# A change to a kernel

A Trainium2 kernel in raw Bass. Each change is traced through the code before it is run; then its result is given, and at the end why.

## The inputs

From the reference program:

~~~python
kernel_name = 'mk_gnn_resnorm_d1_gnn_r8_4a25e2'
_drawn_inputs = setup_inputs
def setup_inputs(seed: int=0):
    np.random.seed(seed)
    _w = jnp.asarray
    def _rec_inputs():
        import jax
        import jax.numpy as jnp
        _gk = jax.random.key(seed)
        x = -0.0005121 + 1.001 * jax.random.normal(jax.random.fold_in(_gk, 1), (12500, 64), jnp.float32)
        src = jax.random.randint(jax.random.fold_in(_gk, 2), (400000,), 0, 12500, jnp.int32)
        dst = jnp.minimum((12500 * jax.random.uniform(jax.random.fold_in(_gk, 3), (400000,)) ** 2.0).astype(jnp.int32), 99999)
        _o = jnp.argsort(dst, stable=True)
        src = src[_o]
        dst = dst[_o]
        edge_attr_64 = -8.16379e-05 + 0.999858 * jax.random.normal(jax.random.fold_in(_gk, 12), (400000, 64), jnp.float32)
        return (x, src, dst, edge_attr_64)
    x, src, dst, edge_attr_64 = _rec_inputs()
    def _L0_gnn_setup():
        import jax, jax.numpy as jnp
        import numpy as np
        N_NODES = 6250
        N_EDGES = 200000
        HID = 64
        key = jax.random.key(seed)
        ks = jax.random.split(key, 8)
        node_feat = jax.random.normal(ks[0], (N_NODES, HID), dtype=jnp.float32)
        edge_feat = jax.random.normal(ks[1], (N_EDGES, HID), dtype=jnp.float32)
        src = jax.random.randint(ks[2], (N_EDGES,), 0, N_NODES, dtype=jnp.int32)
        dst = jax.random.randint(ks[3], (N_EDGES,), 0, N_NODES, dtype=jnp.int32)
        s1 = 1.0 / np.sqrt(HID)
        s2 = 1.0 / np.sqrt(2 * HID)
        W1 = jax.random.uniform(ks[4], (HID, 2 * HID), jnp.float32, -s1, s1)
        b1 = jax.random.uniform(ks[5], (2 * HID,), jnp.float32, -s1, s1)
        W2 = jax.random.uniform(ks[6], (2 * HID, HID), jnp.float32, -s2, s2)
        b2 = jax.random.uniform(ks[7], (HID,), jnp.float32, -s2, s2)
        return {'node_feat': node_feat, 'edge_feat': edge_feat, 'src': src, 'dst': dst, 'W1': W1, 'b1': b1, 'W2': W2, 'b2': b2}
    _L0_gnn_all = _L0_gnn_setup()
    _L0_gnn_in = {k: v for k, v in _L0_gnn_all.items() if k in ('W1', 'b1', 'W2', 'b2')}
    del _L0_gnn_all
    return {'x': x, 'src': src, 'dst': dst, 'edge_attr_64': edge_attr_64, 'L0_gnn_W1': _L0_gnn_in['W1'], 'L0_gnn_b1': _L0_gnn_in['b1'], 'L0_gnn_W2': _L0_gnn_in['W2'], 'L0_gnn_b2': _L0_gnn_in['b2']}
def setup_inputs(seed=0):
    import zlib
    import numpy as np
    out = dict(_drawn_inputs(seed))
    spreads = {}
    factors = {'L0_gnn_b1': 3.143}
    for name, (base, spread) in spreads.items():
        noise = np.random.default_rng([zlib.crc32(name.encode()), seed]).standard_normal(out[name].shape)
        drawn = base * np.exp(spread * noise) if base else spread * noise
        out[name] = jnp.asarray(drawn.astype(out[name].dtype))
    for name, factor in factors.items():
        out[name] = (out[name] * factor).astype(out[name].dtype)
    return out
~~~

## The kernel

This version passes the check below. Parts that the changes do not touch are left out, as marked.

~~~python
import math
import numpy as np
from collections import namedtuple
from contextlib import ExitStack
import concourse.bass as bass
from concourse import mybir
P = 128
LN_EPS = 1e-5
PARTS = 3
TOP = 256
CROWS = 84
FINE = 16
RARE = 1e-7
Unit = namedtuple("Unit", "first width nodes block row passes")
Slot = namedtuple("Slot", "group col n width key_cols pieces")
Piece = namedtuple("Piece", "unit at cols opens closes")
def rare_above(mean, cap):
    if mean >= cap:
        return False
    term, total, k = math.exp(-mean + (cap + 1) * math.log(mean) - math.lgamma(cap + 2)), 0.0, cap + 1
    while term > 1e-30:
        total, k = total + term, k + 1
        term *= mean / k
    return total <= RARE
def plan(n_nodes, n_edges, counted, hi):
    before = lambda n: n_edges * math.sqrt(min(n, n_nodes) / n_nodes)
# ... lines 27 to 30 left out
    def runs(n, w):
        d, t = before(n + w) - before(n), 1
        while not rare_above(d, P * t - (FINE - 1)):
            t += 1
        return t
# ... lines 36 to 77 left out
def within(value, top):
    return value if isinstance(value, int) else value.with_bounds(min_val=0, max_val=top)
def timeline(units, slots, groups, gathered, counted):
    cost = [x.n * (195 + 92 * x.width) + 500 for x in slots]
    S, total = len(slots), sum(cost)
    FIRST, LAST = 90.0, 36.0 + 6.6 * gathered + 1.4 * groups
# ... lines 84 to 99 left out
    for place, (_, kind, i) in enumerate(jobs):
# ... lines 101 to 105 left out
def build(nc, x, src, dst, edge_attr, w1, b1, w2, b2, out):
    f32, i32, i16, bf16 = mybir.dt.float32, mybir.dt.int32, mybir.dt.int16, mybir.dt.bfloat16
    f16 = mybir.dt.float16
    ALU, ACT, AX = mybir.AluOpType, mybir.ActivationFunctionType, mybir.AxisListType
    N, D = x.shape
    E = src.shape[0]
    HID = w1.shape[1]
    TILES = 5
    CHUNK = P * TILES
    NCH = E // CHUNK
    ROWS = NCH // TILES
    ROW = TILES * CHUNK
    RT = TILES * TILES
    CCH = CROWS * TILES
    GCH = NCH - CCH
    COUNTED = CCH * CHUNK
    assert NCH * CHUNK == E and ROWS * TILES == NCH and ROWS <= P
    SHIFT = 6
    WIN = 1 << SHIFT
    NWIN = -(-N // WIN)
    width_of = lambda kind, i: WIN
    HI = -(-N // P)
    LOG_P = P.bit_length() - 1
    FH = 8
    FN = FH * P
    FB = N // FN
    FREST = HI - FB * FH
    LAST = N - (HI - 1) * P
    AGG = max(HI * P, N + WIN)
    assert FB % 2 == 0 and FREST == 2 and FREST * P <= 512
    FINES = ROW // FINE
    CFINE = CROWS * FINES
    UNITS, SLOTS, WINDOWS, RANGES = plan(N, E, COUNTED, HI)
    NU, NS, GROUPS = len(UNITS), len(SLOTS), len(RANGES)
    BLOCKS = UNITS[-1].block + 1
    assert UNITS[-1].first + UNITS[-1].nodes <= N and BLOCKS >= 4 and GROUPS <= P
    SPAN = max(b - a for a, b in RANGES)
    REC = 3 * FINE
    RUN = P // FINE
    PAD = max(0, max(RANGES[r // P][1] + RUN * j + RUN for r, (_, _, j) in enumerate(WINDOWS)) - CFINE)
    assert PAD <= 5 * P
    DENSE = [u for u, x in enumerate(UNITS) if max(x.passes) * P > TOP]
    LIST = GROUPS * P
    BLOCK_UNITS = [[u for u, x in enumerate(UNITS) if x.block == b] for b in range(BLOCKS)]
    BLOCK_ROWS = [sum(UNITS[u].nodes for u in us) for us in BLOCK_UNITS]
    BLOCK_NODE = [UNITS[us[0]].first for us in BLOCK_UNITS]
    UNIT_END = {p.unit: s for s, x in enumerate(SLOTS) for p in x.pieces if p.closes}
    BLOCK_END = [UNIT_END[us[-1]] for us in BLOCK_UNITS]
    PIECES = [(s, k) for s, x in enumerate(SLOTS) for k in range(len(x.pieces))]
    SLOT_PIECES = [sum(len(x.pieces) for x in SLOTS[:s + 1]) for s in range(NS)]
    UNIT_PIECES = {SLOTS[s].pieces[k].unit: n + 1 for n, (s, k) in enumerate(PIECES)}
    BANKS = 3
    GROUP_FIRST = [next(s for s, x in enumerate(SLOTS) if x.group == g) for g in range(GROUPS)]
    GROUP_LAST = [max(s for s, x in enumerate(SLOTS) if x.group == g) for g in range(GROUPS)]
    GATHERS_AT, JOBS_AT = timeline(UNITS, SLOTS, GROUPS, GCH, CCH)
    PLACE = {(kind, i): place for jobs in JOBS_AT for place, kind, i in jobs}
    at_slots = lambda pairs: {s: [g for t, g in pairs if t == s] for s in {t for t, _ in pairs}}
    EARLY_GROUPS = 2
    later = range(EARLY_GROUPS, GROUPS)
    SEARCH_LOAD = at_slots([(max(0, GROUP_FIRST[g] - 18), g) for g in later])
    SEARCH = at_slots([(max(0, GROUP_FIRST[g] - 11), g) for g in later])
    SUBTRACT = at_slots([(max(0, GROUP_FIRST[g] - 5), g) for g in later])
    TURN_TABLE = at_slots([(max(0, GROUP_FIRST[g] - 6), g) for g in later])
    MULTIPLY, TURN_SUMS, ADD_SUMS = {}, {}, {}
# ... lines 170 to 174 left out
        to = min(s0 + n + 2, NS)
# ... lines 176 to 179 left out
    XC = PARTS * D + 1
    LAG = 2
    OSLOTS = 4
    RING = 3
    TABLES = 3
    GSLOTS, XSLOTS, CSLOTS = 8, 5, 6
# ... lines 186 to 191 left out
    record_dram = nc.dram_tensor("edge_records", (CFINE + PAD, REC), i16, kind="Internal").ap()
    most_dram = nc.dram_tensor("fine_most", (CFINE,), i16, kind="Internal").ap()
    chunk_dram = nc.dram_tensor("chunk_rows", (2, NCH), i32, kind="Internal").ap()
    with ExitStack() as ctx:
        def sb(name, shape, dt=f32):
            return ctx.enter_context(nc.sbuf_tensor(name, shape, dt))
        def sem(name):
            return ctx.enter_context(nc.semaphore(name))
# ... lines 200 to 215 left out
        cmsg = sb("cmsg", [P, CSLOTS * TILES * D])
        gmsg = sb("gmsg", [P, GSLOTS * TILES * D])
        xmsg = sb("xmsg", [P, XSLOTS * TILES * D])
        onehot = [sb(f"onehot{s}", [P, TILES * WIN]) for s in range(OSLOTS)]
# ... lines 220 to 261 left out
        XH = HI // 2
# ... lines 263 to 274 left out
        counted_ps = ctx.enter_context(nc.psum_tensor("counted_ps", [P, 2048], f32))
# ... lines 276 to 280 left out
        chunk_ps = [ctx.enter_context(nc.psum_tensor(f"chunk_ps{k}", [P, 512], f32)) for k in range(2)]
        sums_ps = ctx.enter_context(nc.psum_tensor("sums_ps", [P, 512], f32))
        turn_ps = ctx.enter_context(nc.psum_tensor("turn_ps", [P, 512], f32))
# ... lines 284 to 291 left out
        taken = {n: sem(f"taken_{n}") for n in ("idx", "rel")}
        most_out, records_out, chunk_out_done, chunk_rows_in = (sem("most_out"), sem("records_out"), sem("chunk_out_done"),
                                                                sem("chunk_rows_in"))
        x_pad, x_ones = sem("x_pad"), sem("x_ones")
        parted = [[sem(f"parted{h}_{k}") for k in range(PARTS)] for h in range(2)]
        rest = [sem("rest0"), sem("rest1")]
        b2_parted, b2_rest = sem("b2_parted"), sem("b2_rest")
        agg_zeroed, degrees_zeroed = sem("agg_zeroed"), sem("degrees_zeroed")
        most_in = [sem("most_in0"), sem("most_in1")]
        searched, run_ready = sem("searched"), sem("run_ready")
        records_in = [sem("records_in0"), sem("records_in1")]
        keys_ready, tables_turned, tables_copied = sem("keys_ready"), sem("tables_turned"), sem("tables_copied")
        slot_made, piece_used, iotas_set = sem("slot_made"), sem("piece_used"), sem("iotas_set")
        unit_kept, unit_checked = sem("unit_kept"), sem("unit_checked")
        block_summed, sums_copied, sums_turned = sem("block_summed"), sem("sums_copied"), sem("sums_turned")
        cin = [sem(f"cin{s}") for s in range(CSLOTS)]
        gin = [sem(f"gin{s}") for s in range(GSLOTS)]
        gathered = [sem(f"gathered{s}") for s in range(XSLOTS)]
        mixed = sem("mixed")
        marked, summed, added = sem("marked"), sem("summed"), sem("added")
        signs_made, signs_summed, redo_step, redo_known = (sem("signs_made"), sem("signs_summed"), sem("redo_step"),
                                                           sem("redo_known"))
        redo_in, redo_gathered, redo_marked = sem("redo_in"), sem("redo_gathered"), sem("redo_marked")
        redo_summed, redo_added = sem("redo_summed"), sem("redo_added")
        redo_done, redo_iota = sem("redo_done"), sem("redo_iota")
        x_res_in = [sem("x_res_in0"), sem("x_res_in1")]
        (hid_summed, hid_ready, y_summed, res_ready, tot_ready, cen_ready, sq_ready, var_ready, std_ready, rstd_ready,
         out_ready) = (sem(n) for n in ("hid_summed", "hid_ready", "y_summed", "res_ready", "tot_ready", "cen_ready",
                                        "sq_ready", "var_ready", "std_ready", "rstd_ready", "out_ready"))
        stored = [sem("stored0"), sem("stored1")]
        block = ctx.enter_context(nc.Block())
        in_chunk = lambda a: a.rearrange("t (s p j) -> t s j p", s=TILES, j=TILES)
        TURNED = {"idx": (in_chunk(src_f), [count_ps[0][:, 0:512], count_ps[0][:, 512:1024]], 4),
                  "rel": (in_chunk(rel), [count_ps[1][:, 0:512], count_ps[1][:, 512:1024]], 4)}
        def turns(name):
            _, banks, per = TURNED[name]
            for g, k in enumerate(range(0, RT, per)):
                n = min(per, RT - k)
                yield k, n, banks[g % 2][:, 0:n * ROWS].rearrange("p (k t) -> p k t", k=n)
        NTURNS = {name: len(list(turns(name))) for name in TURNED}
        ADDED = {}
        half_of = lambda key: key[1] % 2 if key[0] == "chunk" else 0
        for s in range(NS + 1):
            for place, _, _ in JOBS_AT[s]:
                if place >= LAG:
                    ADDED["chunk", place - LAG] = len(ADDED) + 1
            if s == NS:
                for place in range(NCH - LAG, NCH):
                    ADDED["chunk", place] = len(ADDED) + 1
            for b in ADD_SUMS.get(s, []):
                ADDED["block", b] = len(ADDED) + 1
        ALL_ADDED = len(ADDED)
        assert ALL_ADDED == NCH + BLOCKS
# ... lines 345 to 347 left out
        LISTS = 0
        runs_of = []
        for r, (b, w, j) in enumerate(WINDOWS):
            if j == 0:
                t = 1
                while r + t < len(WINDOWS) and WINDOWS[r + t][2] == t:
                    t += 1
                if runs_of and runs_of[-1][2:] == (w, t):
# ... lines 356 to 358 left out
        NLISTS = 2 * len(runs_of) + 2
        CONSTS = 9
        @block.sync
        def _(sp):
            sp.dma_start(src_i, src_v).then_inc(src_in, 16)
            sp.dma_start(dst_i, dst_v).then_inc(dst_in, 16)
            def load_gathered(k):
                s = k % GSLOTS
                sp.dma_start(gmsg[:, s * TILES * D:(s + 1) * TILES * D], edge_v[CCH + k]).then_inc(gin[s], 16)
            def load_counted(i):
                s = i % CSLOTS
                sp.dma_start(cmsg[:, s * TILES * D:(s + 1) * TILES * D], edge_v[i]).then_inc(cin[s], 16)
            def load_most(g):
                a, b = RANGES[g]
                if g >= 2:
                    sp.wait_ge(searched, g - 1)
                sp.dma_start(most_b[g % 2][:, 0:b - a],
                             most_dram[a:b].rearrange("(o n) -> o n", o=1).broadcast_to([P, b - a])).then_inc(most_in[g % 2], 16)
# ... lines 377 to 379 left out
            for k, of in enumerate((node_list, run_list)):
                sp.dma_start(list_i[k], of.rearrange("o (g p) -> o g p", g=GROUPS)).then_inc(lists_moved, 16)
            sp.wait_ge(consts_made, 1)
            sp.dma_start(record_dram[CFINE:CFINE + PAD, :].rearrange("(a b) k -> a (b k)", b=1),
# ... lines 384 to 386 left out
            for half in range(2):
                sp.dma_start(w1_sb[half * D:(half + 1) * D, :], w1).then_inc(weights_in, 16)
            sp.dma_start(w2_sb[:, :], w2).then_inc(weights_in, 16)
            sp.dma_start(b1_sb[:, :], b1.rearrange("(h o) -> h o", o=1)).then_inc(weights_in, 16)
# ... lines 391 to 407 left out
            for s in range(NS + 1):
                for g in SEARCH_LOAD.get(s, []):
                    load_most(g)
                for place, kind, i in JOBS_AT[s]:
                    after = i + (GSLOTS if kind == "gather" else CSLOTS)
                    if after < (GCH if kind == "gather" else CCH):
                        sp.wait_ge(summed, place + 1)
                        if kind == "gather":
                            load_gathered(after)
# ... lines 417 to 421 left out
            with sp.If(0 < redo):
                for k, row in enumerate((extra_row, least_row)):
                    sp.dma_start(row, chunk_dram[k:k + 1, :]).then_inc(chunk_rows_in, 16)
                with sp.Fori(1, NCH + 1) as after:
                    c = (after - 1).with_bounds(min_val=0, max_val=NCH - 1)
                    sp.wait_ge(redo_done, after)
                    sp.dma_start(gmsg[:, 0:TILES * D], edge_v[c]).then_inc(redo_in, 16)
                    sp.dma_start(idx_redo[:, :], src_c[c]).then_inc(redo_in, 16)
            def load_x(b, k):
                sp.dma_start(x_res[k], x_v[:, bass.ds(within(b * FH, (FB - 1) * FH), FH), :]).then_inc(x_res_in[k], 16)
# ... lines 432 to 434 left out
            def store(b, k):
                sp.wait_ge(out_ready, b + 1)
                sp.dma_start(out_v[:, bass.ds(within(b * FH, (FB - 1) * FH), FH), :], outb[k]).then_inc(stored[k], 16)
# ... lines 438 to 453 left out
        def _(pool):
            nc.gpsimd.memset(pad_out, 1.0e7).then_inc(consts_made, 1)
            nc.gpsimd.memset(ident[:, :], 0.0).then_inc(idents_made, 1)
            pool.wait_ge(idents_made, 1)
            nc.gpsimd.affine_select(out=ident[:, :], in_=ident[:, :], compare_op=ALU.not_equal, fill=1.0, base=0,
                                    pattern=[[-1, P]], channel_multiplier=1).then_inc(idents_made, 1)
            def iota(to, pattern, base, done):
                nc.gpsimd.iota(to, pattern=pattern, base=base, channel_multiplier=0,
                               allow_small_or_imprecise_dtypes=True).then_inc(done, 1)
            for r, n, w, t in runs_of:
                iota(node_list[:, r:r + n * t], [[w, n], [0, t]], WINDOWS[r][0], lists_made)
                iota(run_list[:, r:r + n * t], [[0, n], [RUN, t]], 0, lists_made)
            used = len(WINDOWS)
            iota(node_list[:, used:LIST] if used < LIST else node_list[:, LIST - 1:LIST], [[0, max(1, LIST - used)]],
                 WINDOWS[-1][0], lists_made)
            iota(run_list[:, used:LIST] if used < LIST else run_list[:, LIST - 1:LIST], [[0, max(1, LIST - used)]],
                 RUN * WINDOWS[-1][2] if used == LIST else 0, lists_made)
            iota(iota_row[:, :], [[1, WIN]], 0, consts_made)
            iota(iota_key[:, :], [[1, 4 * HI]], 1, consts_made)
            iota(iota_lo[:, :], [[1, P]], 0, consts_made)
            nc.gpsimd.memset(ones_b[:, :], 1.0).then_inc(consts_made, 1)
            nc.gpsimd.memset(zeros_b[:, :], 0.0).then_inc(consts_made, 1)
            nc.gpsimd.memset(eps[:, :], LN_EPS).then_inc(consts_made, 1)
            nc.gpsimd.memset(less_top[:, :], -float(TOP)).then_inc(consts_made, 1)
            nc.gpsimd.memset(zero[:, :], 0.0).then_inc(consts_made, 1)
            nc.gpsimd.memset(ones_f[:, :], 1.0).then_inc(signs_made, 1)
            nc.gpsimd.memset(signs[:, :], 0.0).then_inc(signs_made, 1)
            nc.gpsimd.memset(degrees[:, :], 0.0).then_inc(degrees_zeroed, 1)
            pool.wait_ge(lists_moved, 32)
            nc.gpsimd.memset(x_all[:, (HI - 1) * D:], 0.0).then_inc(x_pad, 1)
            def gather(k, j):
                t = k % XSLOTS
                if k >= XSLOTS and j == 0:
                    pool.wait_ge(mixed, k - XSLOTS + 1)
                at, of = t * TILES + j, k * TILES + j
                pool.indirect_dma_start(xmsg[:, at * D:(at + 1) * D], None, x,
                                        bass.IndirectOffsetOnAxis(ap=idx_t[:, of:of + 1], axis=0)
                                        ).then_inc(gathered[t], 16)
            def load_records(g):
                pool.wait_ge(run_ready, g + 1)
                pool.wait_ge(records_out, 32)
                if g >= 2:
                    pool.wait_ge(tables_turned, g - 1)
                pool.indirect_dma_start(records[g % 2][:, :], None, record_dram,
                                        bass.IndirectOffsetOnAxis(ap=run_at[g % 2][:, 0:1], axis=0)
                                        ).then_inc(records_in[g % 2], 16)
            pool.wait_ge(taken["idx"], NTURNS["idx"])
            for s in range(NS + 1):
                for g in SEARCH.get(s - 3, []):
                    load_records(g)
                for k, j in GATHERS_AT[s]:
                    gather(k, j)
                    if (k, j) == (2, 4):
                        for g in range(EARLY_GROUPS):
                            load_records(g)
            pool.wait_ge(redo_known, 1)
            redo = pool.value_load(redo_i[0:1, 0:1], min_val=0, max_val=1)
            with pool.If(0 < redo):
                nc.gpsimd.iota(win_start, pattern=[[WIN, NWIN]], base=0, channel_multiplier=0,
                               allow_small_or_imprecise_dtypes=True).then_inc(redo_iota, 1)
                with pool.Fori(32, 32 * NCH + 1, 32) as due:
                    pool.wait_ge(consts_made, CONSTS)
                    pool.wait_ge(redo_in, due)
                    for j in range(TILES):
                        pool.indirect_dma_start(gmsg[:, j * D:(j + 1) * D], None, x,
                                                bass.IndirectOffsetOnAxis(ap=idx_redo[:, j:j + 1], axis=0),
                                                compute_op=ALU.add).then_inc(redo_gathered, 16)
            def normalize(b, k, n=FH, first=False):
                pool.wait_ge(rstd_ready, b + 1)
                if not first:
                    pool.wait_ge(stored[k], b * 8 - 8 * k)
                nc.gpsimd.tensor_tensor(outb[k][:, 0:n, :], cen[k][:, 0:n, :],
                                        rstd[k][:, 0:n].unsqueeze(2).broadcast_to([P, n, D]),
                                        ALU.mult).then_inc(out_ready, 1)
            normalize(0, 0, first=True)
            normalize(1, 1, first=True)
            with pool.Fori(2, FB, 2) as b:
                normalize(b, 0)
                normalize(b + 1, 1)
            normalize(FB, 0, FREST)
        @block.scalar
        def _(act):
            act.wait_ge(src_in, 16)
            nc.scalar.copy(src_f, src_i).then_inc(src_copied, 1)
            def part(h, k):
                if k == 0:
                    act.wait_ge(x_in, 32)
                else:
                    act.wait_ge(rest[h], k)
                nc.scalar.copy(x_part(h, k),
                               x_half[h].rearrange("p (h f) -> p h f", h=XH)).then_inc(parted[h][k], 1)
# ... lines 545 to 552 left out
            def copy_tables(g):
                act.wait_ge(tables_turned, g + 1)
                if g >= TABLES:
                    act.wait_ge(slot_made, GROUP_LAST[g - TABLES] + 1)
                nc.scalar.activation(tables[g % TABLES][:, :, :], turn_ps[:, 0:2 * P].unsqueeze(2).broadcast_to([P, 2 * P, 2]),
                                     ACT.Relu, bias=zero[:, 0:1]).then_inc(tables_copied, 1)
# ... lines 559 to 565 left out
            def keep_unit(u):
# ... lines 567 to 577 left out
                to = counts[unit.block % 2][:, :].rearrange("p (h r) -> p h r", r=P)[:, :, unit.row:unit.row + unit.nodes]
                nc.scalar.copy(to, ps.rearrange("p (n h) -> p h n", h=HI)).then_inc(unit_kept, 1)
                if u in DENSE:
                    act.wait_ge(unit_kept, u + 1)
# ... lines 582 to 584 left out
            def copy_sums(b):
                n = BLOCK_ROWS[b]
                act.wait_ge(block_summed, b + 1)
                if b >= 1:
                    act.wait_ge(sums_turned, b)
                else:
                    act.wait_ge(degrees_zeroed, 1)
                nc.scalar.copy(degrees[0:n, b:b + 1], sums_ps[0:n, XC - 1:XC])
                nc.scalar.copy(sums[0:n, 0:XC - 1], sums_ps[0:n, 0:XC - 1]).then_inc(sums_copied, 1)
# ... lines 594 to 609 left out
            def relu(b, k, n=FH, first=False):
                act.wait_ge(hid_summed, b + 1)
                if not first:
                    act.wait_ge(y_summed, b - 1)
                nc.scalar.activation(hid[k][:, 0:n * P], count_ps[k][:, 0:n * P], ACT.Relu,
                                     bias=b1_sb[:, 0:1]).then_inc(hid_ready, 1)
            def square(b, k, n=FH):
                act.wait_ge(cen_ready, b + 1)
                nc.scalar.activation(sq[k][:, 0:n, :], cen[k][:, 0:n, :], ACT.Square).then_inc(sq_ready, 1)
            def root(b, k, n=FH):
                act.wait_ge(var_ready, b + 1)
                nc.scalar.activation(std[k][:, 0:n], var[k][:, 0:n], ACT.Sqrt, bias=eps[:, 0:1],
                                     scale=1.0 / D).then_inc(std_ready, 1)
# ... lines 623 to 637 left out
        def _(dve):
            chain = [0]
            def link(ins):
                chain[0] += 1
                ins.then_inc(step, 1)
                dve.wait_ge(step, chain[0])
# ... lines 644 to 646 left out
            nc.vector.scalar_tensor_tensor(out=record_out[:, :, FINE:FINE + FINE // 2].bitcast(f16),
                                           in0=fine(hi_i[0:CROWS, :]), scalar=-float(P), in1=fine(src_i[0:CROWS, :]),
                                           op0=ALU.mult, op1=ALU.add).then_inc(records_made, 1)
            dve.wait_ge(dst_in, 16)
            nc.vector.tensor_reduce(most[:, :], fine(dst_i), axis=AX.X, op=ALU.max).then_inc(most_made, 1)
            nc.vector.scalar_tensor_tensor(out=record_out[:, :, 0:FINE], in0=fine(dst_i[0:CROWS, :]), scalar=float(HI),
                                           in1=fine(hi_i[0:CROWS, :]), op0=ALU.mult, op1=ALU.add).then_inc(records_made, 1)
            link(nc.vector.tensor_reduce(least[:, :], dst_i.rearrange("t (s e) -> t s e", s=TILES), axis=AX.X, op=ALU.min))
            nc.vector.tensor_tensor(rel.rearrange("t (s e) -> t s e", s=TILES), dst_i.rearrange("t (s e) -> t s e", s=TILES),
# ... lines 656 to 661 left out
            link(nc.vector.tensor_reduce(chunk_most[:, :], most[:, :].rearrange("t (s k) -> t s k", s=TILES), axis=AX.X,
                                         op=ALU.max))
            link(nc.vector.tensor_tensor(span_i[:, :], chunk_most[:, :], least[:, :], ALU.subtract))
            nc.vector.tensor_scalar(chunk_out[:, 0, :], span_i[:, :], SHIFT, None, ALU.arith_shift_right).then_inc(chunk_made, 1)
# ... lines 666 to 670 left out
            nc.vector.tensor_scalar(node_key[:, :], turn_ps[:, 0:GROUPS], float(HI), -1.0, ALU.mult,
                                    ALU.add).then_inc(list_kept, 1)
            nc.vector.tensor_copy(run_t[:, :], turn_ps[:, P:P + GROUPS]).then_inc(list_kept, 1)
            dve.wait_ge(list_kept, 3)
            def search(g):
                a, b = RANGES[g]
                dve.wait_ge(most_in[g % 2], 16 * (g // 2 + 1))
                nc.vector.tensor_scalar(less_b[:, 0:b - a], most_b[g % 2][:, 0:b - a], node_t[:, g:g + 1], 0.0, ALU.is_lt,
                                        ALU.add, accum_out=found[g % 2][:, 0:1]).then_inc(searched, 1)
                dve.wait_ge(searched, g + 1)
                if g >= 2:
                    dve.wait_ge(records_in[g % 2], 16 * (g // 2))
                nc.vector.scalar_tensor_tensor(out=run_at[g % 2][:, :], in0=found[g % 2][:, :], scalar=float(a),
                                               in1=run_t[:, g:g + 1], op0=ALU.add, op1=ALU.add).then_inc(run_ready, 1)
            def subtract(g):
                dve.wait_ge(records_in[g % 2], 16 * (g // 2 + 1))
                if g >= 2:
                    dve.wait_ge(tables_turned, g - 1)
                low = records[g % 2][:, :].bitcast(f16).rearrange("p (b k) -> p b k", k=REC)[:, :, 2 * FINE:REC]
                nc.vector.tensor_copy(lows[g % 2][:, :].rearrange("p (b e) -> p b e", e=FINE), low).then_inc(keys_ready, 1)
                of = records[g % 2][:, :].bitcast(f32).rearrange("p (b k) -> p b k", k=REC // 2)[:, :, 0:FINE]
                nc.vector.tensor_scalar(keys[g % 2][:, :].rearrange("p (b e) -> p b e", e=FINE), of, node_key[:, g:g + 1],
                                        float(8 * HI), ALU.subtract, ALU.min).then_inc(keys_ready, 1)
            for g in range(EARLY_GROUPS):
                search(g)
            for g, (k, n, ps) in enumerate(turns("rel")):
                dve.wait_ge(turned["rel"], g + 1)
                nc.vector.tensor_copy(rel_t[:, :].rearrange("p (t k) -> p k t", k=RT)[:, k:k + n, :],
                                      ps).then_inc(taken["rel"], 1)
            for g in range(EARLY_GROUPS):
                subtract(g)
            dve.wait_ge(taken["rel"], NTURNS["rel"])
            dve.wait_ge(agg_zeroed, 1)
            dve.wait_ge(consts_made, CONSTS)
            dve.wait_ge(chunk_made, 2)
            nc.vector.tensor_copy(key_pairs, iota_key[:, :].bitcast(f32)).then_inc(iotas_set, 1)
            nc.vector.tensor_copy(lo_pairs, iota_lo[:, :].bitcast(f32)).then_inc(iotas_set, 1)
            nc.vector.tensor_copy(node_ps, iota_row[:, :]).then_inc(iotas_set, 1)
            dve.wait_ge(iotas_set, 3)
            def mix(k):
                s, t = k % GSLOTS, k % XSLOTS
                dve.wait_ge(gin[s], 16 * (k // GSLOTS + 1))
                dve.wait_ge(gathered[t], 16 * TILES * (k // XSLOTS + 1))
                to = gmsg[:, s * TILES * D:(s + 1) * TILES * D]
                nc.vector.tensor_tensor(to, to, xmsg[:, t * TILES * D:(t + 1) * TILES * D], ALU.add).then_inc(mixed, 1)
            def mark(place, kind, i):
                c = i if kind == "count" else CCH + i
                if place >= OSLOTS:
                    dve.wait_ge(summed, place - OSLOTS + 1)
                nc.vector.tensor_tensor(
                    onehot[place % OSLOTS][:, :].rearrange("p (j n) -> p j n", j=TILES),
                    node_ps.unsqueeze(1).broadcast_to([P, TILES, WIN]),
                    rel_t[:, c * TILES:(c + 1) * TILES].unsqueeze(2).broadcast_to([P, TILES, WIN]),
                    ALU.is_equal).then_inc(marked, 1)
            JOB = {place: (kind, i) for jobs in JOBS_AT for place, kind, i in jobs}
            at_regs = {kind: [dve.alloc_register(f"at_{kind}{k}") for k in range(TILES)] for kind in ("gather", "count")}
            def add(place):
                kind, i = JOB[place]
                if i % TILES == 0:
                    row = (i if kind == "count" else CCH + i) // TILES
                    dve.load(at_regs[kind], chunk_out[row:row + 1, 1, :])
                at = dve.snap(at_regs[kind][i % TILES], min_val=0, max_val=N - 1)
                before = ADDED_BEFORE["chunk", place]
                dve.wait_ge(summed, min(place | 1, NCH - 1) + 1)
                if before:
                    dve.wait_ge(added, before)
                w = width_of(kind, i)
                to = halves[place % 2][:, bass.ds(at, w)]
                nc.vector.tensor_tensor(to, to, chunk_ps[place // 2 % 2][place % 2 * D:(place % 2 + 1) * D, 0:w],
                                        ALU.add).then_inc(added, 1)
            def add_sums(b):
                n, first = BLOCK_ROWS[b], BLOCK_NODE[b]
                dve.wait_ge(sums_turned, b + 1)
                if ADDED_BEFORE["block", b]:
                    dve.wait_ge(added, ADDED_BEFORE["block", b])
                to = halves[0][:, first:first + n]
                nc.vector.tensor_tensor(to, to, turn_ps[0:D, 256:256 + n], ALU.add).then_inc(added, 1)
            def make_slot(s):
                slot = SLOTS[s]
# ... lines 750 to 752 left out
                    dve.wait_ge(piece_used, SLOT_PIECES[s - RING])
                table = tables[slot.group % TABLES]
                nc.vector.tensor_tensor(
                    oh_lo[s % RING][:, 0:n * P].rearrange("p (k n o) -> p k n o", k=n, o=2),
                    lo_ps.rearrange("p (n o) -> p n o", o=2).unsqueeze(1).broadcast_to([P, n, P // 2, 2]),
                    table[:, P + slot.col:P + slot.col + n, :].unsqueeze(2).broadcast_to([P, n, P // 2, 2]), ALU.is_equal)
                nc.vector.tensor_tensor(
                    oh_key[s % RING][:, 0:n * w].rearrange("p (k n o) -> p k n o", k=n, o=2),
                    key_ps[:, 0:w].rearrange("p (n o) -> p n o", o=2).unsqueeze(1).broadcast_to([P, n, w // 2, 2]),
                    table[:, slot.col:slot.col + n, :].unsqueeze(2).broadcast_to([P, n, w // 2, 2]),
                    ALU.is_equal).then_inc(slot_made, 1)
            def take_part(h, k):
                dve.wait_ge(parted[h][k], 1)
                left = x_half[h].rearrange("p (h f) -> p h f", h=XH)
                nc.vector.tensor_tensor(left, left, x_part(h, k), ALU.subtract).then_inc(rest[h], 1)
            for s in range(NS + 1):
                for place, kind, i in JOBS_AT[s]:
                    mark(place, kind, i)
                    if kind == "gather":
                        mix(i)
                    if place >= LAG:
                        add(place - LAG)
                if s == NS:
                    for place in range(NCH - LAG, NCH):
                        add(place)
                for g in SEARCH.get(s, []):
                    search(g)
                for g in SUBTRACT.get(s, []):
                    subtract(g)
                for b in ADD_SUMS.get(s, []):
                    add_sums(b)
                if s in (3, 7):
                    k = s // 4
                    for h in range(2):
                        take_part(h, k)
                    dve.wait_ge(b2_parted, k + 1)
                    nc.vector.tensor_tensor(b2_sb[:, :], b2_sb[:, :], b2_parts[:, k, :], ALU.subtract).then_inc(b2_rest, 1)
                if s < NS:
                    make_slot(s)
            dve.wait_ge(unit_kept, NU)
            dve.wait_ge(unit_checked, len(DENSE))
            dve.wait_ge(sums_copied, BLOCKS)
            dve.wait_ge(signs_made, 2)
            nc.vector.tensor_reduce(signs[:, 0:1], degrees[:, :], axis=AX.X, op=ALU.add).then_inc(signs_made, 1)
            nc.vector.tensor_reduce(signs[:, 1:2], over[:, :], axis=AX.X, op=ALU.max).then_inc(signs_made, 1)
            nc.vector.tensor_reduce(signs[0:ROWS, 2:3], chunk_out[:, 0, :], axis=AX.X, op=ALU.max).then_inc(signs_made, 1)
            dve.wait_ge(signs_summed, 1)
            nc.vector.tensor_scalar(signs_row[:, 0:1], sums_ps[0:1, 256:257], float(COUNTED), None,
                                    ALU.not_equal).then_inc(redo_step, 1)
            nc.vector.tensor_reduce(signs_row[:, 1:2], sums_ps[0:1, 257:259], axis=AX.X, op=ALU.add).then_inc(redo_step, 1)
            dve.wait_ge(redo_step, 2)
            nc.vector.tensor_tensor(signs_row[:, 2:3], signs_row[:, 0:1], signs_row[:, 1:2], ALU.add).then_inc(redo_step, 1)
            dve.wait_ge(redo_step, 3)
            nc.vector.tensor_scalar(redo_i[:, :], signs_row[:, 2:3], 1.0, None, ALU.min).then_inc(redo_known, 1)
# ... lines 807 to 810 left out
            with dve.If(0 < redo):
# ... lines 812 to 817 left out
                with dve.Fori(0, NCH) as c:
# ... lines 819 to 822 left out
                    with dve.Fori(0, extra + 1) as w:
                        due = dve.snap(more, min_val=1, max_val=NCH * NWIN)
                        nc.vector.scalar_tensor_tensor(
# ... lines 826 to 828 left out
                            in1=rel_t[:, bass.ds(c * TILES, TILES)].unsqueeze(2).broadcast_to([P, TILES, WIN]),
                            op0=ALU.add, op1=ALU.is_equal).then_inc(redo_marked, 1)
                        dve.wait_ge(redo_summed, due)
                        to = halves[0][:, bass.ds((first_at + w * WIN).with_bounds(min_val=0, max_val=N - 1), WIN)]
                        nc.vector.tensor_tensor(to, to, chunk_ps[0][0:D, 0:WIN], ALU.add).then_inc(redo_added, 1)
                        dve.wait_ge(redo_added, due)
                        dve.reg_add(more, more, 1)
                    nc.vector.memset(signs_row[:, 3:4], 0.0).then_inc(redo_done, 1)
            def center(b, k, n=FH):
                dve.wait_ge(y_summed, b + 1)
                dve.wait_ge(x_res_in[k], b * 8 + (16 - 8 * k) if n == FH else b * 8 + 32)
                y = chunk_ps[k][:, 0:n * D].rearrange("p (h f) -> p h f", h=n)
                nc.vector.tensor_tensor(res[k][:, 0:n, :], y, x_res[k][:, 0:n, :], ALU.add).then_inc(res_ready, 1)
                dve.wait_ge(res_ready, b + 1)
                nc.vector.tensor_reduce(tot[k][:, 0:n], res[k][:, 0:n, :], axis=AX.X, op=ALU.add).then_inc(tot_ready, 1)
                dve.wait_ge(tot_ready, b + 1)
                nc.vector.scalar_tensor_tensor(
                    out=cen[k][:, 0:n, :], in0=tot[k][:, 0:n].unsqueeze(2).broadcast_to([P, n, D]),
                    scalar=-1.0 / D, in1=res[k][:, 0:n, :], op0=ALU.mult, op1=ALU.add).then_inc(cen_ready, 1)
            def variance(b, k, n=FH):
                dve.wait_ge(sq_ready, b + 1)
                nc.vector.tensor_reduce(var[k][:, 0:n], sq[k][:, 0:n, :], axis=AX.X, op=ALU.add).then_inc(var_ready, 1)
            def invert(b, k, n=FH):
                dve.wait_ge(std_ready, b + 1)
                nc.vector.reciprocal(rstd[k][:, 0:n], std[k][:, 0:n]).then_inc(rstd_ready, 1)
            def recenter(b, k, n=FH):
                dve.wait_ge(out_ready, b - 1)
                center(b, k, n)
# ... lines 857 to 869 left out
            invert(FB, 0, FREST)
        @block.tensor
        def _(pe):
            pe.wait_ge(idents_made, 2)
            def turn(name):
                flat, _, _ = TURNED[name]
                for g, (k, n, ps) in enumerate(turns(name)):
                    if g >= 2:
                        pe.wait_ge(taken[name], g - 1)
                    for i in range(n):
                        s, j = divmod(k + i, TILES)
                        tr = nc.tensor.transpose(ps[:, i, :], flat[0:ROWS, s, j, :], ident[0:ROWS, 0:ROWS])
                    tr.then_inc(turned[name], 1)
            pe.wait_ge(src_copied, 1)
            turn("idx")
            pe.wait_ge(list_read, 2)
            for k in range(2):
                tr = nc.tensor.transpose(turn_ps[:, k * P:k * P + GROUPS], list_f[k], ident[0:GROUPS, 0:GROUPS])
            tr.then_inc(list_turned, 1)
            pe.wait_ge(rel_made, 1)
            turn("rel")
            pe.wait_ge(list_kept, 3)
            def turn_table(g, added_sums=0):
                pe.wait_ge(keys_ready, 2 * g + 2)
                pe.wait_ge(idents_made, 3)
                if g:
                    pe.wait_ge(tables_copied, g)
                if added_sums:
                    pe.wait_ge(added, added_sums)
                nc.tensor.transpose(turn_ps[:, 0:P], keys[g % 2][:, :], ident[:, :])
                nc.tensor.matmul(turn_ps[:, P:2 * P], lows[g % 2][:, :], ident_h[:, :], start=True, stop=True).then_inc(tables_turned, 1)
            for g in range(EARLY_GROUPS):
                turn_table(g)
            pe.wait_ge(taken["rel"], NTURNS["rel"])
            pe.wait_ge(taken["idx"], NTURNS["idx"])
            def rows_of(place, kind, i):
                if kind == "count":
                    s = i % CSLOTS
                    pe.wait_ge(cin[s], 16 * (i // CSLOTS + 1))
                    return cmsg[:, s * TILES * D:(s + 1) * TILES * D]
                s = i % GSLOTS
                pe.wait_ge(mixed, i + 1)
                return gmsg[:, s * TILES * D:(s + 1) * TILES * D]
            def products(pair):
                first = pair[0][0]
                if first >= 4:
                    pe.wait_ge(added, ADDED["chunk", first - 3])
                pe.wait_ge(marked, pair[-1][0] + 1)
                rows = [rows_of(*job) for job in pair]
                for j in range(TILES):
                    for half, (place, kind, i) in enumerate(pair):
                        w = width_of(kind, i)
                        mm = nc.tensor.matmul(chunk_ps[place // 2 % 2][half * D:(half + 1) * D, 0:w], rows[half][:, j * D:(j + 1) * D],
                                              onehot[place % OSLOTS][:, j * w:(j + 1) * w], start=(j == 0),
                                              stop=(j == TILES - 1))
                        if j == TILES - 1:
                            mm.then_inc(summed, 1)
            def count_slot(s):
                slot = SLOTS[s]
                pe.wait_ge(slot_made, s + 1)
                for piece in slot.pieces:
                    u = piece.unit
                    if piece.opens and u >= BANKS:
                        pe.wait_ge(unit_kept, u - BANKS + 1)
                        if u - BANKS in DENSE:
                            pe.wait_ge(unit_checked, DENSE.index(u - BANKS) + 1)
                    for k, col in enumerate(piece.cols):
                        n = piece.at + k
                        mm = nc.tensor.matmul(unit_ps[u % BANKS][:, col:col + slot.key_cols],
                                              oh_lo[s % RING][:, n * P:(n + 1) * P],
                                              oh_key[s % RING][:, n * slot.key_cols:(n + 1) * slot.key_cols],
                                              start=(piece.opens and k == 0), stop=False, skip_group_check=True)
                    mm.then_inc(piece_used, 1)
            def multiply(b, h0, h1):
                n = BLOCK_ROWS[b]
# ... lines 945 to 951 left out
                for h in range(h0, h1):
                    mm = nc.tensor.matmul(sums_ps[0:n, 0:XC], counts[b % 2][:, h * P:h * P + n],
                                          x_parts[:, h * XC:(h + 1) * XC], start=(h == 0), stop=(h == HI - 1))
                if h1 == HI:
                    mm.then_inc(block_summed, 1)
            def turn_sums(b, tables_due):
                n = BLOCK_ROWS[b]
                pe.wait_ge(sums_copied, b + 1)
                pe.wait_ge(tables_copied, tables_due)
                if b:
                    pe.wait_ge(added, ADDED["block", b - 1])
                for k in range(PARTS):
                    mm = nc.tensor.matmul(turn_ps[0:D, 256:256 + n], sums[0:n, k * D:(k + 1) * D], ident[0:n, 0:n],
                                          start=(k == 0), stop=(k == PARTS - 1))
                mm.then_inc(sums_turned, 1)
            tables_due, last_turned = EARLY_GROUPS, None
            for s in range(NS + 1):
                for k in range(0, len(JOBS_AT[s]), 2):
                    products(JOBS_AT[s][k:k + 2])
                late = {b for b, _, _ in MULTIPLY.get(s, [])}
# ... lines 972 to 988 left out
            pe.wait_ge(signs_made, 5)
            nc.tensor.matmul(sums_ps[0:1, 256:259], ones_f[:, :], signs[:, :], start=True, stop=True).then_inc(signs_summed, 1)
            pe.wait_ge(redo_known, 1)
            redo = pe.value_load(redo_i[0:1, 0:1], min_val=0, max_val=1)
            more = pe.alloc_register("extra_windows_pe")
            extra_reg = [pe.alloc_register("extra_pe")]
            with pe.If(0 < redo):
                pe.reg_mov(more, 1)
                pe.wait_ge(chunk_rows_in, 32)
                with pe.Fori(0, NCH) as c:
# ... lines 999 to 1001 left out
                    with pe.Fori(0, extra + 1) as w:
                        pe.wait_ge(redo_marked, pe.snap(more, min_val=1, max_val=NCH * NWIN))
                        for j in range(TILES):
                            mm = nc.tensor.matmul(chunk_ps[0][0:D, 0:WIN], gmsg[:, j * D:(j + 1) * D],
                                                  onehot[0][:, j * WIN:(j + 1) * WIN], start=(j == 0), stop=(j == TILES - 1))
                        mm.then_inc(redo_summed, 1)
                        pe.reg_add(more, more, 1)
                pe.wait_ge(redo_done, NCH + 1)
                nc.tensor.matmul(sums_ps[:, 0:1], ones_b[:, :], ones_b[:, 0:1], start=True, stop=True)
            def hidden(b, k, n=FH, first=False):
                if not first:
                    pe.wait_ge(hid_ready, b - 1)
                for o in range(0, n * P, 512):
                    m = min(512, n * P - o)
                    mm = nc.tensor.matmul(count_ps[k][:, o:o + m], w1_sb[:, :], lists[:, bass.ds(within(b * FN + o, AGG - m), m)],
                                          start=True, stop=True)
                mm.then_inc(hid_summed, 1)
            def project(b, k, n=FH, first=False):
                pe.wait_ge(hid_ready, b + 1)
                if not first:
                    pe.wait_ge(res_ready, b - 1)
                for part in range(PARTS):
                    nc.tensor.matmul(chunk_ps[k][:, 0:n * D], ones_b[0:1, :],
                                     b2_parts[:, part:part + 1, :].broadcast_to([1, n, D]), start=(part == 0), stop=False,
                                     skip_group_check=True)
                for i in range(n):
                    mm = nc.tensor.matmul(chunk_ps[k][:, i * D:(i + 1) * D], hid[k][:, i * P:(i + 1) * P], w2_sb[:, :],
                                          start=False, stop=(i == n - 1), skip_group_check=True)
                mm.then_inc(y_summed, 1)
            hidden(0, 0, first=True)
            hidden(1, 1, first=True)
# ... lines 1033 to 1044 left out
INPUTS = ["x", "src", "dst", "edge_attr_64", "L0_gnn_W1", "L0_gnn_b1", "L0_gnn_W2", "L0_gnn_b2"]
def kernel(**inputs):
# ... lines 1047 to 1050 left out
    for name in INPUTS:
        a = np.ascontiguousarray(inputs[name])
        arrays[f"in_{name}"] = a
        args.append(nc.dram_tensor(f"in_{name}", a.shape, mybir.dt.from_np(a.dtype), kind="ExternalInput").ap())
    shape = inputs["x"].shape
    args.append(nc.dram_tensor("out_nodes", shape, mybir.dt.float32, kind="ExternalOutput").ap())
# ... lines 1057 to 1060 left out
~~~

## The check

Each version is built for the chip and then run in the instruction-level simulator with its race detector on. The run must end, and the outputs must be finite and agree with the reference within bounds. A version can fail by a data race, a semaphore race, a deadlock, NaN or inf, wrong values, a read of memory that it has not written, or a refusal by the build. The simulator fills memory that was never written with NaN and refuses most reads of bytes that still belong to an earlier tile.

## Change 1, to the kernel above

~~~diff
--- before.py
+++ after.py
@@ -307,7 +307,6 @@
         cin = [sem(f"cin{s}") for s in range(CSLOTS)]
         gin = [sem(f"gin{s}") for s in range(GSLOTS)]
         gathered = [sem(f"gathered{s}") for s in range(XSLOTS)]
-        mixed = sem("mixed")
         marked, summed, added = sem("marked"), sem("summed"), sem("added")
         signs_made, signs_summed, redo_step, redo_known = (sem("signs_made"), sem("signs_summed"), sem("redo_step"),
                                                            sem("redo_known"))
@@ -484,7 +483,7 @@
             def gather(k, j):
                 t = k % XSLOTS
                 if k >= XSLOTS and j == 0:
-                    pool.wait_ge(mixed, k - XSLOTS + 1)
+                    pool.wait_ge(summed, PLACE["gather", k - XSLOTS] + 1)
                 at, of = t * TILES + j, k * TILES + j
                 pool.indirect_dma_start(xmsg[:, at * D:(at + 1) * D], None, x,
                                         bass.IndirectOffsetOnAxis(ap=idx_t[:, of:of + 1], axis=0)
@@ -707,12 +706,6 @@
             nc.vector.tensor_copy(lo_pairs, iota_lo[:, :].bitcast(f32)).then_inc(iotas_set, 1)
             nc.vector.tensor_copy(node_ps, iota_row[:, :]).then_inc(iotas_set, 1)
             dve.wait_ge(iotas_set, 3)
-            def mix(k):
-                s, t = k % GSLOTS, k % XSLOTS
-                dve.wait_ge(gin[s], 16 * (k // GSLOTS + 1))
-                dve.wait_ge(gathered[t], 16 * TILES * (k // XSLOTS + 1))
-                to = gmsg[:, s * TILES * D:(s + 1) * TILES * D]
-                nc.vector.tensor_tensor(to, to, xmsg[:, t * TILES * D:(t + 1) * TILES * D], ALU.add).then_inc(mixed, 1)
             def mark(place, kind, i):
                 c = i if kind == "count" else CCH + i
                 if place >= OSLOTS:
@@ -768,8 +761,6 @@
             for s in range(NS + 1):
                 for place, kind, i in JOBS_AT[s]:
                     mark(place, kind, i)
-                    if kind == "gather":
-                        mix(i)
                     if place >= LAG:
                         add(place - LAG)
                 if s == NS:
@@ -906,24 +897,27 @@
                 if kind == "count":
                     s = i % CSLOTS
                     pe.wait_ge(cin[s], 16 * (i // CSLOTS + 1))
-                    return cmsg[:, s * TILES * D:(s + 1) * TILES * D]
-                s = i % GSLOTS
-                pe.wait_ge(mixed, i + 1)
-                return gmsg[:, s * TILES * D:(s + 1) * TILES * D]
+                    return [cmsg[:, s * TILES * D:(s + 1) * TILES * D]]
+                s, t = i % GSLOTS, i % XSLOTS
+                pe.wait_ge(gin[s], 16 * (i // GSLOTS + 1))
+                pe.wait_ge(gathered[t], 16 * TILES * (i // XSLOTS + 1))
+                return [gmsg[:, s * TILES * D:(s + 1) * TILES * D], xmsg[:, t * TILES * D:(t + 1) * TILES * D]]
             def products(pair):
                 first = pair[0][0]
                 if first >= 4:
                     pe.wait_ge(added, ADDED["chunk", first - 3])
                 pe.wait_ge(marked, pair[-1][0] + 1)
                 rows = [rows_of(*job) for job in pair]
-                for j in range(TILES):
+                steps = [[(of, j) for of in parts for j in range(TILES)] for parts in rows]
+                for n in range(max(len(x) for x in steps)):
                     for half, (place, kind, i) in enumerate(pair):
-                        w = width_of(kind, i)
-                        mm = nc.tensor.matmul(chunk_ps[place // 2 % 2][half * D:(half + 1) * D, 0:w], rows[half][:, j * D:(j + 1) * D],
-                                              onehot[place % OSLOTS][:, j * w:(j + 1) * w], start=(j == 0),
-                                              stop=(j == TILES - 1))
-                        if j == TILES - 1:
-                            mm.then_inc(summed, 1)
+                        if n < len(steps[half]):
+                            (of, j), w = steps[half][n], width_of(kind, i)
+                            last = n + 1 == len(steps[half])
+                            mm = nc.tensor.matmul(chunk_ps[place // 2 % 2][half * D:(half + 1) * D, 0:w], of[:, j * D:(j + 1) * D],
+                                                  onehot[place % OSLOTS][:, j * w:(j + 1) * w], start=(n == 0), stop=last)
+                            if last:
+                                mm.then_inc(summed, 1)
             def count_slot(s):
                 slot = SLOTS[s]
                 pe.wait_ge(slot_made, s + 1)
~~~

### Trace

1. The diff in order.
   - Semaphore `mixed` is deleted.
   - `gather(k, j)` on Pool now guards its `xmsg` slot with `summed >= PLACE["gather", k-5] + 1`.
   - `mix` and its call on Vector are deleted, with their waits on `gin` and `gathered`.
   - `rows_of` on PE waits for `gin` and `gathered` itself, and returns a list of one part (count) or two (gather: `gmsg`, then `xmsg`).
   - `products` runs 5 steps for a count and 10 for a gather. The halves are interleaved by step, and `summed` is incremented at each half's own last step.

2. Sizes. E = 400000 and CHUNK = 640, so NCH = 625. CCH = 84*5 = 420 and GCH = 205. Gathers are about one job in three. `XSLOTS` = 5, `GSLOTS` = 8, `OSLOTS` = 4.

3. Do the producer waits that left with `mix` reappear? The old waits were `gin[s]` at 16*(k//8+1) and `gathered[t]` at 80*(k//5+1). PE now has both with the same formulas. For gather 0: `gin[0] >= 16`, `gathered[0] >= 80`. For gather 7: `gin[7] >= 16`, `gathered[2] >= 160`. For gather 204: s = 4, t = 4, `gin[4] >= 416`, `gathered[4] >= 3280`. Each gather slot receives five DMAs of 16, so 80 is the full count. A next round on a slot needs the guard of step 7, so an early fill is impossible only if that guard holds. The first reads are after the writes.

4. Are the new operands legal? `xmsg` is f32 in SBUF and becomes a stationary operand of [128, 64], like `gmsg`. The moving operand is 64 columns of `onehot`. The sum `onehot.T`-wise of edge rows plus node rows equals the old sum of their sums, apart from f32 rounding.

5. Does PSUM accumulation survive? Half 0 writes partitions 0-63 and half 1 writes 64-127 of one bank. The Trainium skill says the bit clearing of a first matmul covers the bank only on the quadrants written, so the halves are independent. `start=(n == 0)` opens each half once, and steps 1 to 9 add. In a mixed pair the count half closes at n = 4, and the gather half goes on in its own quadrants. Vector reads the bank in `add` only after `summed >= (place | 1) + 1`, which is both halves' increments. No collision arises there.

6. Which value of `summed` belongs to which place? Before, both halves ended at j = 4, half 0 first, so value p+1 meant place p was finished. Now, by pair kind, with p even:
   - (count, count): n = 4, half 0 gives p+1, half 1 gives p+2. Unchanged.
   - (gather, gather): n = 9, same order. Unchanged.
   - (count p, gather p+1): count gives p+1 at n = 4, gather gives p+2 at n = 9. Correct.
   - (gather p, count p+1): the count is done at n = 4 and gives p+1. The gather gives p+2 at n = 9. Value p+1 no longer means that place p is done.

   Matmuls complete in program order, so at value p+1 exactly the steps n = 0..4 of both halves are finished, and steps 5..9 of the gather remain.

7. Who waits for value p+1 of such a gather p?
   - SP: `sp.wait_ge(summed, place + 1)` and then `load_gathered(after)` into the same `gmsg` slot. `steps` lists the `gmsg` part first, so its reads are n = 0..4, and the gather half at n = 4 is issued before the count half at n = 4. These reads are done, so `gmsg` closes.
   - Vector: `mark(p+4)` overwrites `onehot[p % 4]`, which steps 5..9 still read, under `summed >= p+1`. Earlier on the same queue, the trip for place p+3 runs `add(p+1)`, whose wait is `min((p+1) | 1, 624) + 1` = p+2. That covers the gather's end, so `onehot` closes.
   - Pool: `gather(k, 0)` with k-5 at place p waits `summed >= p+1`, and `gather(k, 0)` to `gather(k, 4)` issue five indirect DMAs into `xmsg[:, t*320 ...]`. Steps 5..9 of the gather at p read exactly those 320 columns.

8. Is there another order for the Pool write? Worked example: gather i = 10 at even place p = 30, count at 31. Pool for k = 15 (t = 0) waits 31. PE reaches 31 when the count at place 31 ends, with `xmsg` slot 0 still to be read five times. Pool's next instruction writes slot 0. The other Pool waits near it (`run_ready`, `records_out`, `tables_turned`) belong to `load_records` and occur only once per group, at two or more places that do not name this chunk. The wait on `mixed`, which used to be the exact release, has gone. Nothing orders the DMA after matmul steps 5..9.

9. Does such a pair exist? `timeline` is partly left out, so the list of places cannot be written down. The printed lines treat the kind per job: `JOBS_AT[s][k:k + 2]` pairs by place alone, `rows_of(*job)` chooses per half, and the new code handles unequal step lists. `enumerate(jobs)` walks one merged sequence with a leading sort-like field. With 205 gathers among 625 places, a gather at an even place followed by a count would be absent only if the unseen lines grouped gathers in pairs or kept them on odd places. No printed line shows such a rule. Gathers 0..199 are all slots later reused, so nearly any such pair exposes the fault.

10. Can the longer wait deadlock? Gather k waits for the products of gather k-5. A pair holds at most two gathers, so PE's own pair never needs a gather that waits for that pair. The relation to `load_records` further down the Pool queue depends on the unseen timeline; no cycle is visible in the printed lines.

11. Remaining places. `redo` reads and writes `gmsg` only, and no printed line still names `mixed`. `ADDED` and the `first - 3` wait in `products` count `added`, whose order is unchanged. The last place, 624, stands alone and gives 625 whichever kind it is.

12. Weighing. Producer waits, PSUM, `gmsg` and `onehot` are ordered. The one unordered access is the Pool DMA into an `xmsg` slot against the last five matmuls of a gather at an even place paired with a count, since the shorter half supplies the increment that the wait takes for the gather's. A race detector should report that as a data race before any value comparison. The doubt that remains is whether the unseen job order ever makes such a pair, and the merged sequence makes it likely.

Verdict before the run: it fails with a data race (chance of passing: 13 in 100).

### Result

The version failed with a data race.

~~~text
RaceCondition: Single-core race (core 0)
WRITE(xmsg) without proper synchronization with prior op READ(xmsg) which is PE instruction #117, but this WRITE is only synchronized with PE instructions through #116. The current op is SDMA packets on SWDGE queue 0 (qPoolDynamic) engines 0,1,2,3,4,5,6,7,8,9,10,11,12,13,14,15 (#47 on engine 0).
Prior Instruction I-20414 :  PE Matmult out=[dt.float32@chunk_ps1_set:[[512, 64], [1, 64]]] in=[dt.float32@onehot2_set:[[320, 128], [1, 64]], dt.float32@xmsg_set+1280:[[1600, 128], [1, 64]]] start_tensor_calc=False stop_tensor_calc=False tile_size=(128, 64) tile_position=(0, 0) 
Current Instruction I-1694 :  PL DMACopy out=[dt.float32@xmsg_set+1280:[[1600, 128], [1, 64]]] in=[dt.float32@in_x_set:[[64, 12500], [1, 64]], dt.int32@idx_t_set+45:[[1025, 128], [1, 1]], R[Pool_last_index_1692]] queue=qPoolDynamic mode=Copy oob_is_err=True cce_op=AluOpType.bypass single_packet=False ant_dge_precooked=False  update:S[gathered4]+=16
~~~

## Trying a fix

Step 7's Pool case. PE #117 reads `xmsg_set+1280`, slot 4, from half 0 of `chunk_ps1`; PE #116 is as far as the wait reaches. The current DMA's `idx_t_set+45` makes it `gather(9, 0)`, guarding against gather 4. The guard must cover both halves of the pair.

~~~diff
--- before.py
+++ after.py
@@ -484,5 +484,5 @@
                 t = k % XSLOTS
                 if k >= XSLOTS and j == 0:
-                    pool.wait_ge(summed, PLACE["gather", k - XSLOTS] + 1)
+                    pool.wait_ge(summed, (PLACE["gather", k - XSLOTS] | 1) + 1)
                 at, of = t * TILES + j, k * TILES + j
                 pool.indirect_dma_start(xmsg[:, at * D:(at + 1) * D], None, x,
~~~

For a gather at even place p the wait becomes p+2, which only the end of both halves supplies; for an odd place it is unchanged. Five gathers follow, so the count stays below 625. `load_gathered` and `mark` remain covered as step 7 shows. The new risk is a deadlock: a gather partner was issued earlier on Pool, but the order against `load_records` rests partly on left-out lines. A cycle there looks unlikely. Chance of passing: 88 in 100.

The patched version passed the check.

The pass, in simulation only (the patched version was not run on a chip), confirms that waiting for p+2 closes the race and that the order against `load_records` did not deadlock. The patch cures the fault. In a (gather, gather) pair it also waits for the partner's last matmul, which the race does not require. "The guard must cover both halves" is too strong: the gather's last step suffices. The deadlock forecast leaned on left-out lines, as it says.

## Why change 1 failed

A count on a shared semaphore by itself releases a buffer only if reaching it implies the buffer's last read; here the shorter half can supply the value p+1 while its partner still reads `xmsg`. Before, `mixed` came from the `ALU.add` that consumed the slot.

On a chip nothing orders the DMA behind those reads either. The Trainium skill gives about 1 µs to a software-generated DMA's first byte; whether stale or new rows are ever read is not run.

The trace in hindsight. The forecast was right, by the true cause. Steps 6 to 8 decided it: "Value p+1 no longer means that place p is done", carried to Pool's write of the `xmsg` slot.

Step 11 is false in "`redo` reads and writes `gmsg` only": its matmuls also read `onehot[0]` and write `chunk_ps[0]`. This does not touch the fault.

Step 9 rested on the left-out `timeline` and guessed that such a pair exists. The reported reader, in half 0 and one PE instruction past the last ordered one, bears the guess out, and so does the patched version: its changed wait differs for gathers at even places alone.

To carry over. When interleaved matmul streams share one counting semaphore and a change makes their lengths unequal, check for every pair kind which stream supplies each value, and whether a wait for place + 1 still implies that place's last read of the buffer to be overwritten, by itself or together with an earlier wait on the same queue.
